# A change to a kernel

A Trainium2 kernel in raw Bass. Each change is traced through the code before it is run; then its result is given, and at the end why.

## The inputs

The reference program's inputs, by name, type and shape:

~~~text
L0_attn_x: float32 [1, 2048, 256]
L0_attn_Wq: float32 [256, 256]
L0_attn_bq: float32 [256]
L0_attn_Wk: float32 [256, 64]
L0_attn_bk: float32 [64]
L0_attn_Wv: float32 [256, 64]
L0_attn_bv: float32 [64]
L0_attn_Wo: float32 [256, 256]
L0_attn_bo: float32 [256]
L0_attn_alpha: float32 [16]
L0_ffn_w_gate_up: float32 [2048, 256]
L0_ffn_w_proj: float32 [256, 1024]
~~~

## The kernel

This version passes the check below. Parts that the changes do not touch are left out, as marked.

~~~python
import concourse.bass as bass
from concourse import mybir
from contextlib import ExitStack
import numpy as np
T, C = 2048, 256
HEADS, GROUPS, D = 16, 4, 16
RATIO = HEADS // GROUPS
F = 4 * C
BLK = 128
NBLK = T // BLK
CH = 512
NCH = T // CH
BPC = CH // BLK
KV = GROUPS * D
QK = C + KV
QKV = C + 2 * KV
QKH = HEADS + GROUPS
PARTS = 6
SPLIT = PARTS * D
ROWS = SPLIT + 3
HSTR = 100
LAG = 2
T_LEFT = [10, 8, 6, 4, 2]
PRING = 3
GW = 64
WPIECE = 512
WCOLS = (2 * F // 128) * C + (C // 128) * F
NPIECE = WCOLS // WPIECE
GU_PIECES = (2 * F // 128) * C // WPIECE
PIECE_PASS = [(2, 0), (2, 1), (2, 2)] + [(3, 0)] * 3 + [(3, 1)] * 3 + [(3, 2)] * 3
BOUND_OK = 40.0
TURN_AHEAD = [[1], []] + [[2, 3]] + [[p + 1] for p in range(3, NBLK // 2 - 1)] + [[]]
def attention_plan():
# ... lines 34 to 36 left out
    for n, (c, i, sb) in enumerate(steps):
        first.setdefault(c, n)
    last0 = first[1] - 1
    for n, (c, i, sb) in enumerate(steps):
# ... lines 41 to 47 left out
        elif 0 < c < NCH - 1:
            left = first[c + 1] - 1 - n
            if left in T_LEFT:
                plan.append(("T", c + 1, T_LEFT.index(left)))
        if c > 0 and n == first[c] + 15:
            plan.append(("O", c - 1))
        if c == NCH - 1 and n in (first[c] + 56, first[c] + 58, first[c] + 60):
            plan.append(("W", (n - first[c] - 56) // 2))
    for n in range(len(steps) - LAG, len(steps)):
        plan.append(("V", n))
    return steps, plan
def layer_kernel(nc, x_d, wq_d, bq_d, wk_d, bk_d, wv_d, bv_d, wo_d, bo_d, alpha_d, wgu_d, wp_d,
                 cos_d, sin_d, out_d):
    f32, bf16, f16, i32 = mybir.dt.float32, mybir.dt.bfloat16, mybir.dt.float16, mybir.dt.int32
    ALU, ACT, AX = mybir.AluOpType, mybir.ActivationFunctionType, mybir.AxisListType
    steps, plan = attention_plan()
    NSTEP = len(steps)
    x_v = x_d.rearrange("a (n p) c -> p (a n) c", p=BLK)
    out_v = out_d.rearrange("a (n p) c -> p (a n) c", p=BLK)
    cos_v = cos_d.rearrange("(n p) d -> p n d", p=BLK)
    sin_v = sin_d.rearrange("(n p) d -> p n d", p=BLK)
    wgu_v = wgu_d.rearrange("(r p) c -> p r c", p=128)
    wp_v = wp_d.rearrange("(r p) c -> p r c", p=128)
    ctx = ExitStack()
    with ctx:
        def sb(name, shape, dt):
            return ctx.enter_context(nc.sbuf_tensor(name, shape, dt))
        def sem(name):
            return ctx.enter_context(nc.semaphore(name))
        x = sb("x", [128, NBLK, C], f32)
        xh = sb("xh", [128, 2, T], f16)
        xl = sb("xl", [128, 2, T], f16)
        wqkv = sb("wqkv", [128, 2, QKV], f32)
        wo = sb("wo", [128, 2, C], f32)
        bqkv = sb("bqkv", [128, QKV], f32)
        bo = sb("bo", [128, C], f32)
        alpha = sb("alpha", [128, HEADS], f32)
        cost = sb("cost", [128, NBLK, D], f32)
        sint = sb("sint", [128, NBLK, D], f32)
        qkv = sb("qkv", [128, NBLK * QKV], f32)
        qkv_v = qkv[:, :].rearrange("p (n c) -> p n c", c=QKV)
        wT = qkv[:, :].bitcast(bf16)
        wguT = wT[:, 0:2 * 2 * F].rearrange("p (a h) -> p a h", a=2)
        wpT = wT[:, 4 * F:4 * F + (F // 128) * C].rearrange("p (h c) -> p h c", c=C)
        vst = sb("vst", [128, NBLK, GROUPS, 2 * D], f32)
        qs = sb("qs", [128, BPC, QKH, HSTR], bf16)
        stacks = sb("stacks", [128, 3 * HEADS * CH], bf16)
        qst = stacks[:, 0:2 * HEADS * CH].rearrange("p (b h t) -> p b h t", b=2, h=HEADS)
        kst = stacks[:, 2 * HEADS * CH:3 * HEADS * CH].rearrange("p (g t) -> p g t", g=GROUPS)
        xT = stacks[:, HEADS * CH:2 * HEADS * CH].bitcast(f32).rearrange("p (a t) -> p a t", a=2)
        probs = sb("probs", [128, PRING * GROUPS * CH], f32)
        probs_v = probs[:, :].rearrange("p (r g t) -> p r g t", r=PRING, g=GROUPS)
        xn = probs[:, 0:NBLK * C].rearrange("p (n c) -> p n c", c=C)
        yraw = sb("yraw", [128, 2, CH], f32)
        ynum = sb("ynum", [128, 2, CH], f32)
        yden = sb("yden", [128, 2, CH], f32)
        ra = sb("ra", [128, BPC * QK], f32)
        rb = sb("rb", [128, BPC * QK], f32)
        w32 = sb("w32", [128, WPIECE], f32)
        wb = sb("wb", [128, WPIECE], bf16)
# ... lines 108 to 114 left out
        warm = sb("warm", [128, 1], f32)
        stats = sb("stats", [128, NBLK, 6], f32)
        mv = sb("mv", [128, NBLK, 2], f32)
        nmr = sb("nmr", [128, NBLK], f32)
# ... lines 119 to 126 left out
        gthn = sb("gthn", [128, WPIECE // GW], f32)
        ash = sb("ash", [128, HEADS], f32)
        amax = sb("amax", [128, 1], f32)
        bigf = sb("bigf", [128, 1], i32)
        NHT = F // 128
        HR = 6
        SS_BANK = 1
        DLAG = 4
# ... lines 135 to 137 left out
        pp = ctx.enter_context(nc.psum_tensor("pp", [128, 8, 512], f32))
        def pair(slot):
            return pp[:, 2 * slot:2 * slot + 2, :]
        def pair16(slot):
            return pair(slot).rearrange("p b t -> p (b t)").bitcast(bf16)
        def acc(i):
            return pp[:, 6 + i % 2, :]
        x_in = [sem(f"x_in{c}") for c in range(NCH)]
        wqkv_in, small_in, wo_in, w_in = sem("wqkv_in"), sem("small_in"), sem("wo_in"), sem("w_in")
        ones_ready, const_ready = sem("ones_ready"), sem("const_ready")
        pool_step = sem("pool_step")
        dve_step = sem("dve_step")
        rstd_ready = sem("rstd_ready")
        xn_dve, xn_ready = sem("xn_dve"), sem("xn_ready")
        xT_psum = sem("xT_psum")
        xT_ready = sem("xT_ready")
        xh_ready = sem("xh_ready")
        xl_ready = sem("xl_ready")
        qkv_psum = sem("qkv_psum")
        qkv_ready = sem("qkv_ready")
        v_ready = sem("v_ready")
        qk_biased = sem("qk_biased")
        stack_ready = sem("stack_ready")
        turned = sem("turned")
        turned_out = sem("turned_out")
        turned_out_act = sem("turned_out_act")
        scores_ready = sem("scores_ready")
        probs_ready = sem("probs_ready")
        masked = sem("masked")
        values_done = sem("values_done")
        acc_out = sem("acc_out")
        y_in = [sem("y_in0"), sem("y_in1")]
        y_ready = sem("y_ready")
        o_psum, o_out = sem("o_psum"), sem("o_out")
        xbo_ready = sem("xbo_ready")
        w_cast = sem("w_cast")
        w_quant = sem("w_quant")
# ... lines 175 to 191 left out
        BY_ACT = [("T", c, k) for c in (0, 1) for k in (1, 3)]
# ... lines 193 to 208 left out
        SLOT = {u: k % 3 for k, (u, _) in enumerate(users)}
        FREED = {u: (users[k - 3][1] if k >= 3 else None) for k, (u, _) in enumerate(users)}
        MASKED = {}
# ... lines 212 to 214 left out
        LASTV = {}
        for n, (c, i, s) in enumerate(steps):
            LASTV[(c, i)] = n
        NT = 5
        PIECES = {(c, i): [] for c in range(NCH) for i in range(RATIO)}
        for k in range(NPIECE):
            PIECES[PIECE_PASS[k]].append(k)
        def offset(n):
            c, _, s = steps[n]
            return max(0, (s - BPC * c) * BLK)
        def turn_out(copy, c, k, src):
            if k == 0:
                return copy(kst[0:ROWS, :, CH * c:CH * (c + 1)].rearrange("p g (n t) -> p n g t", n=BPC),
                            src[0:ROWS, :].rearrange("p (n g t) -> p n g t", n=BPC, g=GROUPS))
            tb = k - 1
            return copy(qst[0:ROWS, c % 2, :, BLK * tb:BLK * (tb + 1)], src[0:ROWS, :].rearrange("p (h t) -> p h t", h=HEADS))
        @block.sync
        def _(sp):
            for c in range(NCH):
                sp.dma_start(x[:, BPC * c:BPC * (c + 1), :], x_v[:, BPC * c:BPC * (c + 1), :]).then_inc(x_in[c], 16)
            for u in range(2):
                for t in range(2):
                    i = 2 * t + u
                    sp.dma_start(wo[64 * u:64 * u + 64, t, :],
                                 wo_d.rearrange("(g i d) n -> i g d n", i=RATIO, d=D)[i]).then_inc(wo_in, 16)
            def load_weights(k):
                if k < GU_PIECES:
                    src = wgu_v[:, 2 * k:2 * k + 2, :]
                    dst = w32[:, :].rearrange("p (r c) -> p r c", c=C)
                else:
                    j = k - GU_PIECES
                    src = wp_v[:, j // 2, (j % 2) * WPIECE:(j % 2 + 1) * WPIECE]
                    dst = w32[:, :]
                sp.dma_start(dst, src).then_inc(w_in, 16)
            load_weights(0)
            for c in range(NCH):
                for i in range(RATIO):
                    for k in PIECES[(c, i)]:
                        if k + 1 < NPIECE:
                            sp.wait_ge(w_cast, k + 1)
                            load_weights(k + 1)
                    sp.wait_ge(acc_out, RATIO * c + i + 1)
                    if i == 0 and c:
                        sp.wait_ge(o_psum, c)
                    half = slice(64 * (i % 2), 64 * (i % 2) + 64)
                    sp.dma_start(ynum[half, i // 2, :], yraw[0:128:2, i % 2, :]).then_inc(y_in[i % 2], 16)
                    sp.dma_start(yden[half, i // 2, :], yraw[1:128:2, i % 2, :]).then_inc(y_in[i % 2], 16)
            for c in range(NCH):
                sp.wait_ge(final_ready, c + 1)
                sp.dma_start(out_v[:, BPC * c:BPC * (c + 1), :], x[:, BPC * c:BPC * (c + 1), :]).then_inc(out_done, 16)
            sp.wait_ge(out_done, 16 * NCH)
        @block.gpsimd
        def _(pool):
            steps_done = [0]
            def link(ins):
                steps_done[0] += 1
                ins.then_inc(pool_step, 1)
                pool.wait_ge(pool_step, steps_done[0])
            nc.gpsimd.memset(ones[:], 1.0).then_inc(ones_ready, 1)
            link(nc.gpsimd.memset(identf[:], 0.0))
            link(nc.gpsimd.affine_select(out=identf[:], in_=identf[:], compare_op=ALU.not_equal, fill=1.0, base=0,
                                         pattern=[[-1, 128]], channel_multiplier=1))
            nc.gpsimd.tensor_copy(identb[:], identf[:])
            link(nc.gpsimd.memset(upneg[:], 0.0))
            nc.gpsimd.affine_select(out=upneg[:], in_=upneg[:], compare_op=ALU.is_ge, fill=-3e38, base=0,
                                    pattern=[[-1, 128]], channel_multiplier=1)
            nc.gpsimd.memset(qs[:, :, HEADS:QKH, SPLIT:ROWS], 1.0)
            nc.gpsimd.memset(vst[:, :, :, 1:2 * D:2], 1.0).then_inc(const_ready, 1)
            for c in range(1, NCH):
                pool.wait_ge(rstd_ready, 2 if c == 1 else 3)
                for b in range(BPC * c, BPC * (c + 1)):
                    nc.gpsimd.tensor_scalar(xn[:, b, :], x[:, b, :], rstd[:, b:b + 1], nmr[:, b:b + 1],
                                            ALU.mult, ALU.add).then_inc(xn_ready, 1)
            pool.wait_ge(small_in, 16 * 7)
            for c in range(NCH):
                pool.wait_ge(qkv_ready, BPC * (c + 1))
                nc.gpsimd.tensor_tensor(
                    vst[:, BPC * c:BPC * (c + 1), :, 0:2 * D:2],
                    qkv_v[:, BPC * c:BPC * (c + 1), QK:QKV].rearrange("p n (g d) -> p n g d", g=GROUPS),
                    bqkv[:, None, QK:QKV].broadcast_to([128, BPC, KV]).rearrange("p n (g d) -> p n g d", g=GROUPS),
                    ALU.add).then_inc(v_ready, 1)
            for c in range(1, NCH):
                rows = qkv_v[:, BPC * c:BPC * (c + 1), 0:QK]
                nc.gpsimd.tensor_tensor(rows, rows, bqkv[:, None, 0:QK].broadcast_to([128, BPC, QK]),
                                        ALU.add).then_inc(qk_biased, 1)
            for c in range(NCH):
                cols = slice(CH * c, CH * (c + 1))
                pool.wait_ge(xh_ready, CH // (2 * BLK) * (c + 1))
                nc.gpsimd.tensor_tensor(xl[:, :, cols], xT[:, :, cols], xh[:, :, cols], ALU.subtract).then_inc(xl_ready, 1)
            for n, (c, i, s) in enumerate(steps):
                if n in MASKED:
                    off = offset(n)
                    for p in range(2):
                        pool.wait_ge(probs_ready, 2 * n + p + 1)
                        v = probs_v[:, n % PRING, 2 * p:2 * p + 2, off:off + BLK]
                        nc.gpsimd.affine_select(out=v, in_=v, compare_op=ALU.is_ge, fill=0.0, base=0,
                                                pattern=[[0, 2], [1, BLK]], channel_multiplier=-1).then_inc(masked, 1)
                if s == BPC * c + BPC - 1 and i == 0:
                    nc.gpsimd.tensor_tensor(x[:, BPC * c:BPC * (c + 1), :], x[:, BPC * c:BPC * (c + 1), :],
                                            bo[:, None, :].broadcast_to([128, BPC, C]), ALU.add).then_inc(xbo_ready, 1)
            for n in range(NCH * NHT):
                c, ht = divmod(n, NHT)
                pool.wait_ge(sq_ready, n + 1)
                if ht == 0:
                    if c >= 2:
                        pool.wait_ge(ss_psum, c - 1)
                    nc.gpsimd.tensor_copy(ssum[:, c % 2, :], sq[:, n % 2, :]).then_inc(ssum_ready, 1)
                else:
                    pool.wait_ge(ssum_ready, n)
                    nc.gpsimd.tensor_tensor(ssum[:, c % 2, :], ssum[:, c % 2, :], sq[:, n % 2, :],
                                            ALU.add).then_inc(ssum_ready, 1)
        @block.scalar
        def _(act):
            act.dma_start(wqkv[:, :, 0:C], wq_d.rearrange("(a p) n -> p a n", p=128)).then_inc(wqkv_in, 16)
            act.dma_start(wqkv[:, :, C:QK], wk_d.rearrange("(a p) n -> p a n", p=128)).then_inc(wqkv_in, 16)
            act.dma_start(wqkv[:, :, QK:QKV], wv_d.rearrange("(a p) n -> p a n", p=128)).then_inc(wqkv_in, 16)
            for dst, src, w in ((bqkv[:, 0:C], bq_d, C), (bqkv[:, C:QK], bk_d, KV), (bqkv[:, QK:QKV], bv_d, KV),
                                (bo[:, :], bo_d, C), (alpha[:, :], alpha_d, HEADS)):
                act.dma_start(dst, src[None, :].broadcast_to([128, w])).then_inc(small_in, 16)
            act.dma_start(cost[:, :, :], cos_v).then_inc(small_in, 16)
            act.dma_start(sint[:, :, :], sin_v).then_inc(small_in, 16)
            act.wait_ge(ones_ready, 1)
            nc.scalar.activation(warm[:, :], ones[:, :], ACT.Exp)
            def x_turned(pb):
                act.wait_ge(xT_psum, pb + 1)
                src = pp[:, pb % 2, :].rearrange("p (a t) -> p a t", a=2)
                cols = slice(2 * BLK * pb, 2 * BLK * (pb + 1))
                nc.scalar.copy(xT[:, :, cols], src).then_inc(xT_ready, 1)
                nc.scalar.copy(xh[:, :, cols], src).then_inc(xh_ready, 1)
            x_turned(0)
            for pb in range(NBLK // 2):
                for p in TURN_AHEAD[pb]:
                    x_turned(p)
                for b in (2 * pb, 2 * pb + 1):
                    act.wait_ge(qkv_psum, b + 1)
                    nc.scalar.copy(qkv_v[:, b, :], pp[:, 2 + b % 4, 0:QKV]).then_inc(qkv_ready, 1)
            def share_turned(c):
                for e in BY_ACT:
                    if e[1] == c:
                        if c == 1:
                            act.wait_ge(xl_ready, NCH)
                        act.wait_ge(turned, NT * c + e[2] + 1)
                        turn_out(nc.scalar.copy, c, e[2], pair16(SLOT[e])).then_inc(turned_out_act, 1)
            share_turned(0)
            for n in range(NSTEP):
# ... lines 360 to 362 left out
                if n >= PRING:
                    act.wait_ge(values_done, n - PRING + 1)
                for p in range(2):
                    act.wait_ge(scores_ready, 2 * n + p + 1)
                    nc.scalar.activation(probs_v[:, n % PRING, 2 * p:2 * p + 2, off:CH],
                                         pair(SLOT[("S", n, p)])[:, :, off:CH], ACT.Exp).then_inc(probs_ready, 1)
            act.wait_ge(values_done, NSTEP)
            N = NCH * NHT
            for n in range(N + 2):
                if n < N:
                    act.wait_ge(gate_psum, n + 1)
                    if n >= 2:
                        act.wait_ge(h_ready, n - 1)
                    nc.scalar.activation(silu[:, n % 2, :], pp[:, 2 * (n % 2), :], ACT.Silu).then_inc(silu_ready, 1)
                if 1 <= n <= N:
                    m = n - 1
                    act.wait_ge(h_ready, m + 1)
                    if m >= HR:
                        act.wait_ge(down_done, m - HR + 1)
                    nc.scalar.copy(hparts[:, m % HR, 0, :], hbuf[:, m % 3, :]).then_inc(h1_ready, 1)
                    if m >= 2:
                        act.wait_ge(ssum_ready, m - 1)
                    nc.scalar.activation(sq[:, m % 2, :], hbuf[:, m % 3, :], ACT.Square).then_inc(sq_ready, 1)
                if n >= 2:
                    m = n - 2
                    act.wait_ge(res_ready, m + 1)
                    nc.scalar.copy(hparts[:, m % HR, 1, :], res[:, m % 3, :]).then_inc(h2_ready, 1)
        @block.vector
        def _(dve):
            count = [0]
            def link(ins):
                count[0] += 1
                ins.then_inc(dve_step, 1)
                dve.wait_ge(dve_step, count[0])
            def rsqrt(y, v, a, b):
                link(nc.vector.tensor_single_scalar(b.bitcast(i32), v.bitcast(i32), 1, ALU.logical_shift_right))
                link(nc.vector.tensor_scalar(y.bitcast(i32), b.bitcast(i32), -1.0, float(0x5f3759df), ALU.mult, ALU.add))
                for _ in range(3):
                    link(nc.vector.tensor_tensor(a, y, y, ALU.mult))
                    link(nc.vector.scalar_tensor_tensor(out=b, in0=a, scalar=-0.5, in1=v, op0=ALU.mult, op1=ALU.mult))
                    link(nc.vector.scalar_tensor_tensor(out=y, in0=b, scalar=1.5, in1=y, op0=ALU.add, op1=ALU.mult))
            def statistics(b0, b1):
                for c in range(b0 // BPC, b1 // BPC):
                    dve.wait_ge(x_in[c], 16)
                    for b in range(BPC * c, BPC * (c + 1)):
                        ins = nc.vector.bn_stats(stats[:, b, :], x[:, b, :])
                link(ins)
                for b in range(b0, b1):
                    ins = nc.vector.bn_aggr(mv[:, b, :], stats[:, b, :])
                link(ins)
                link(nc.vector.tensor_scalar(n2[:, b0:b1], mv[:, b0:b1, 1], 1e-5, None, ALU.add))
                rsqrt(rstd[:, b0:b1], n2[:, b0:b1], nva[:, b0:b1], nvb[:, b0:b1])
                nc.vector.scalar_tensor_tensor(out=nmr[:, b0:b1], in0=mv[:, b0:b1, 0], scalar=-1.0, in1=rstd[:, b0:b1],
                                               op0=ALU.mult, op1=ALU.mult).then_inc(rstd_ready, 1)
            def guard():
                link(nc.vector.scalar_tensor_tensor(out=ash[:, :], in0=alpha[:, :], scalar=-1.0, in1=alpha[:, :],
                                                    op0=ALU.mult, op1=ALU.min))
                link(nc.vector.tensor_reduce(amax[:, :], ash[:, :], AX.X, ALU.min))
                nc.vector.tensor_scalar(bigf[:, :], amax[:, :], -BOUND_OK, None, ALU.is_lt).then_inc(big_ready, 1)
                nc.vector.memset(gsum[:, :], 0.0).then_inc(rm_done, 1)
                d = [qs[:, :, 0:HEADS, SPLIT + k] for k in range(3)]
                rest = nva[:, 0:BPC * HEADS].rearrange("p (n h) -> p n h", n=BPC)
                full = ash[:, None, :].broadcast_to([128, BPC, HEADS])
                link(nc.vector.tensor_copy(d[0], full))
                link(nc.vector.tensor_tensor(rest, full, d[0], ALU.subtract))
                link(nc.vector.tensor_copy(d[1], rest))
                link(nc.vector.tensor_tensor(d[2], rest, d[1], ALU.subtract))
            NH = BPC * QKH
            def heads(t):
                return t[:, :].rearrange("p (n h d) -> p n h d", n=BPC, d=D)
            def flat(t):
                return t[:, :].rearrange("p (h d) -> p h d", d=D)
            def rope_a(c):
                rows = qkv_v[:, BPC * c:BPC * (c + 1), 0:QK]
                ra_n, rb_n = (t[:, :].rearrange("p (n c) -> p n c", n=BPC) for t in (ra, rb))
                if c == 0:
                    for b in range(BPC):
                        dve.wait_ge(qkv_ready, b + 1)
                        link(nc.vector.tensor_tensor(rows[:, b], rows[:, b], bqkv[:, 0:QK], ALU.add))
                        link(nc.vector.tensor_tensor(rb_n[:, b], rows[:, b], rows[:, b], ALU.mult))
                        link(nc.vector.tensor_reduce(n2[:, QKH * b:QKH * (b + 1)], flat(rb)[:, QKH * b:QKH * (b + 1)],
                                                     AX.X, ALU.add))
                else:
                    dve.wait_ge(qk_biased, c)
                    link(nc.vector.tensor_tensor(rb_n, rows, rows, ALU.mult))
                    link(nc.vector.tensor_reduce(n2[:, 0:NH], flat(rb), AX.X, ALU.add))
                link(nc.vector.tensor_scalar(nvy[:, :], n2[:, :], 1e-30, None, ALU.max))
                root = rb[:, 0:NH]
                rsqrt(root, nvy[:, :], nva[:, :], nvb[:, :])
                link(nc.vector.tensor_tensor(nva[:, :], n2[:, :], root, ALU.mult))
                link(nc.vector.tensor_scalar(nvb[:, :], nva[:, :], 1e-6, None, ALU.add))
                link(nc.vector.reciprocal(n2[:, :], nvb[:, :]))
                n2q = n2[:, :].rearrange("p (n h) -> p n h", n=BPC)[:, :, 0:HEADS]
                link(nc.vector.tensor_tensor(n2q, n2q, alpha[:, None, :].broadcast_to([128, BPC, HEADS]), ALU.mult))
                link(nc.vector.tensor_tensor(heads(ra), rows.rearrange("p n (h d) -> p n h d", d=D),
                                             n2[:, :].rearrange("p (n h) -> p n h", n=BPC)[:, :, :, None].broadcast_to(
                                                 [128, BPC, QKH, D]), ALU.mult))
            def rope_b(c):
                b0 = BPC * c
                for tb in range(BPC):
                    sw = heads(ra)[:, tb].rearrange("p h (e o) -> p h e o", o=2)[:, :, :, ::-1]
                    ins = nc.vector.tensor_tensor(
                        heads(rb)[:, tb].rearrange("p h (e o) -> p h e o", o=2), sw,
                        sint[:, b0 + tb, :].rearrange("p (e o) -> p e o", o=2)[:, None, :, :].broadcast_to([128, QKH, D // 2, 2]),
                        ALU.mult)
                link(ins)
                link(nc.vector.tensor_tensor(heads(ra), heads(ra),
                                             cost[:, b0:b0 + BPC, None, :].broadcast_to([128, BPC, QKH, D]), ALU.mult))
                link(nc.vector.tensor_tensor(ra[:, :], ra[:, :], rb[:, :], ALU.add))
            def rope_c(c):
                if c:
                    dve.wait_ge(turned, NT * c)
                def slots(h0, h1, first, last, stride=1):
                    s = qs[:, :, h0:h1, 0:SPLIT].rearrange("p n h (s d) -> p n h s d", d=D)
                    return [s[:, :, :, k, :] for k in range(first, last + 1, stride)]
                val, rest = heads(ra), heads(rb)
                q, k = slice(0, HEADS), slice(HEADS, QKH)
                q1, q2, q3 = slots(0, HEADS, 0, 2), slots(0, HEADS, 3, 4), slots(0, HEADS, 5, 5)
                k1, k2, k3 = slots(HEADS, QKH, 1, 5, 2), slots(HEADS, QKH, 2, 4, 2), slots(HEADS, QKH, 0, 0)
                nc.vector.tensor_copy(q1[0], val[:, :, q, :])
                link(nc.vector.tensor_copy(k1[0], val[:, :, k, :]))
                nc.vector.tensor_tensor(rest[:, :, q, :], val[:, :, q, :], q1[0], ALU.subtract)
                link(nc.vector.tensor_tensor(rest[:, :, k, :], val[:, :, k, :], k1[0], ALU.subtract))
                nc.vector.tensor_copy(q2[0], rest[:, :, q, :])
                link(nc.vector.tensor_copy(k2[0], rest[:, :, k, :]))
                nc.vector.tensor_tensor(q3[0], rest[:, :, q, :], q2[0], ALU.subtract)
                nc.vector.tensor_tensor(k3[0], rest[:, :, k, :], k2[0], ALU.subtract)
                for d, s in ((q1[1], q1[0]), (q1[2], q1[0]), (q2[1], q2[0]), (k1[1], k1[0]), (k1[2], k1[0]), (k2[1], k2[0])):
                    ins = nc.vector.tensor_copy(d, s)
                ins.then_inc(stack_ready, 1)
            def quantise(k):
                G = WPIECE // GW
                dve.wait_ge(w_in, 16 * (k + 1))
                if k:
                    dve.wait_ge(w_quant, k)
                def g3(t):
                    return t.rearrange("p (g w) -> p g w", w=GW)
                nc.vector.tensor_copy(wb[:, :], w32[:, :]).then_inc(w_cast, 1)
                dve.wait_ge(w_cast, k + 1)
                link(nc.vector.tensor_reduce(gsum[:, :], g3(wb[:, :]), AX.X, ALU.add, apply_absolute_value=True))
                link(nc.vector.tensor_scalar(gsc[:, :], gsum[:, :], 1.0 / GW, None, ALU.mult))
                link(nc.vector.tensor_scalar(gsc[:, :], gsc[:, :], 1e-8, None, ALU.max))
                link(nc.vector.tensor_scalar(gthr[:, :], gsc[:, :], 257.0 / 512.0, None, ALU.mult))
                link(nc.vector.tensor_scalar(gthn[:, :], gthr[:, :], -1.0, None, ALU.mult))
                nc.vector.tensor_tensor(g3(wpos[:, :]), g3(wb[:, :]), gthr[:, :, None].broadcast_to([128, G, GW]), ALU.is_gt)
                link(nc.vector.tensor_tensor(g3(wneg[:, :]), g3(wb[:, :]), gthn[:, :, None].broadcast_to([128, G, GW]), ALU.is_lt))
                link(nc.vector.tensor_tensor(wpos[:, :], wpos[:, :], wneg[:, :], ALU.subtract))
                link(nc.vector.tensor_tensor(g3(wpos[:, :]), g3(wpos[:, :]), gsc[:, :, None].broadcast_to([128, G, GW]), ALU.mult))
                link(nc.vector.tensor_tensor(wneg[:, :], wpos[:, :], wb[:, :], ALU.subtract))
                nc.vector.tensor_tensor(wq[:, WPIECE * k:WPIECE * (k + 1)], wb[:, :], wneg[:, :], ALU.add).then_inc(w_quant, 1)
            def normalise(c, t):
                for k in range(2):
                    dve.wait_ge(y_in[k], 64 * c + 32 * (t + 1))
                link(nc.vector.reciprocal(yden[:, t, :], yden[:, t, :]))
                nc.vector.tensor_tensor(ynum[:, t, :], ynum[:, t, :], yden[:, t, :], ALU.mult).then_inc(y_ready, 1)
            def row_maxima(c):
# ... lines 519 to 524 left out
                with nc.vector.Fori(0, GROUPS) as g:
                    with nc.vector.Fori(0, RATIO) as i:
                        for tb in range(BPC):
# ... lines 528 to 531 left out
                            def then(ins):
                                ins.then_inc(rm_step, 1)
                                dve.wait_ge(rm_step, done.pop(0))
                            dve.wait_ge(rm_scores, g * (RATIO * BPC) + i * BPC + (base + tb + 1))
                            then(nc.vector.tensor_tensor(rb[:, 0:BLK], s[:, width - BLK:width], upneg[:, :], ALU.add))
                            then(nc.vector.tensor_reduce(m[:, 0:1], rb[:, 0:BLK], AX.X, ALU.max, negate=True))
                            if width > BLK:
                                then(nc.vector.tensor_reduce(m[:, 1:2], s[:, 0:width - BLK], AX.X, ALU.max, negate=True))
                                nc.vector.tensor_tensor(m[:, 0:1], m[:, 0:1], m[:, 1:2], ALU.min).then_inc(rm_done, 1)
                            else:
                                nc.vector.tensor_copy(m[:, 2:3], m[:, 0:1]).then_inc(rm_done, 1)
                            dve.wait_ge(rm_done, g * (RATIO * BPC) + i * BPC + (base + tb + 2))
                            then(nc.vector.tensor_copy(parts[:, 0:1], m[:, 0:1]))
                            then(nc.vector.tensor_tensor(m[:, 1:2], m[:, 0:1], parts[:, 0:1], ALU.subtract))
                            then(nc.vector.tensor_copy(parts[:, 1:2], m[:, 1:2]))
                            then(nc.vector.tensor_tensor(parts[:, 2:3], m[:, 1:2], parts[:, 1:2], ALU.subtract))
                            nc.vector.tensor_copy(qs[:, tb, bass.ds(g * RATIO + i, 1), SPLIT:ROWS],
                                                  parts[:, None, :]).then_inc(rm_written, 1)
                            dve.wait_ge(rm_written, g * (RATIO * BPC) + i * BPC + (base + tb + 1))
                for tb in range(BPC):
                    dve.wait_ge(rm_turned, BPC * c + tb + 1)
                    turn_out(nc.vector.tensor_copy, c, tb + 1, pair16(2)).then_inc(rm_turned_out, 1)
            def inverse_rms(c):
                dve.wait_ge(ss_psum, c + 1)
                msq, inv, a, b = n2[:, 0:BPC], nvy[:, 0:BPC], nva[:, 0:BPC], nvb[:, 0:BPC]
                nc.vector.tensor_scalar(msq, pp[:, SS_BANK, 0:BPC], 1.0 / F, float(np.finfo(np.float32).eps),
                                        ALU.mult, ALU.add).then_inc(ss_out, 1)
                dve.wait_ge(ss_out, c + 1)
                rsqrt(inv, msq, a, b)
            def final(c):
                dve.wait_ge(down_done, NHT * (c + 1))
                for tb in range(BPC):
                    xb = x[:, BPC * c + tb, :]
                    ins = nc.vector.scalar_tensor_tensor(out=xb, in0=pp[:, 4 + tb, 0:C], scalar=nvy[:, tb:tb + 1],
                                                         in1=xb, op0=ALU.mult, op1=ALU.add)
                ins.then_inc(final_ready, 1)
            statistics(0, BPC)
            dve.wait_ge(rstd_ready, 1)
            for b in range(BPC):
                nc.vector.tensor_scalar(xn[:, b, :], x[:, b, :], rstd[:, b:b + 1], nmr[:, b:b + 1],
                                        ALU.mult, ALU.add).then_inc(xn_dve, 1)
            statistics(BPC, 2 * BPC)
            dve.wait_ge(small_in, 16 * 7)
            guard()
            statistics(2 * BPC, NBLK)
            dve.wait_ge(const_ready, 1)
            rope_a(0)
            rope_b(0)
            rope_c(0)
            big = nc.vector.value_load(bigf[0:1, 0:1], min_val=0, max_val=1)
            for e in plan:
                if e[0] == "T":
                    _, c, k = e
                    if c == 1 and k == 0:
                        dve.wait_ge(xl_ready, NCH)
                    if e not in BY_ACT:
                        dve.wait_ge(turned, NT * c + k + 1)
                        turn_out(nc.vector.tensor_copy, c, k, pair16(SLOT[e])).then_inc(turned_out, 1)
                elif e[0] == "R":
                    c = e[1]
                    with nc.vector.If(big > 0):
                        row_maxima(c)
                elif e[0] == "S":
                    if e[1] == 0:
                        rope_a(1)
                elif e[0] == "O":
                    c = e[1]
                    dve.wait_ge(xbo_ready, c + 1)
                    dve.wait_ge(o_psum, c + 1)
                    rows = x[:, BPC * c:BPC * (c + 1), :]
                    nc.vector.tensor_tensor(rows, pair(SLOT[e]).rearrange("p b (n c) -> p (b n) c", c=C), rows,
                                            ALU.add).then_inc(o_out, 1)
                elif e[0] == "W":
                    u = e[1]
                    dve.wait_ge(w_turned, u + 1)
                    src = pair16(SLOT[e])
                    if u < 2:
                        ins = nc.vector.tensor_copy(wguT[:, :, F * u:F * (u + 1)], src.rearrange("p (a h) -> p a h", a=2))
                    else:
                        ins = nc.vector.tensor_copy(wpT[:, :, :], src.rearrange("p (h c) -> p h c", c=C))
                    ins.then_inc(w_turned_out, 1)
                elif e[0] == "V":
                    n = e[1]
                    c, i, s = steps[n]
                    if n == LASTV[(c, i)]:
                        dve.wait_ge(values_done, n + 1)
                        p = RATIO * c + i
                        if p >= 2:
                            dve.wait_ge(y_in[i % 2], 32 * (p // 2))
                        nc.vector.tensor_copy(yraw[:, i % 2, :], acc(i)).then_inc(acc_out, 1)
                        if c + 1 < NCH and i == 0:
                            rope_b(c + 1)
                        if c + 1 < NCH and i == 1:
                            rope_c(c + 1)
                        if i == 2:
                            normalise(c, 0)
                        if i == RATIO - 1 and c + 2 < NCH:
                            rope_a(c + 2)
                        if i == RATIO - 1:
                            normalise(c, 1)
                        for k in PIECES.get((c, i + 1) if i < RATIO - 1 else (c + 1, 0), []):
                            quantise(k)
            dve.wait_ge(o_psum, NCH)
            dve.wait_ge(xbo_ready, NCH)
            rows = x[:, BPC * (NCH - 1):NBLK, :]
            nc.vector.tensor_tensor(rows, pair(2).rearrange("p b (n c) -> p (b n) c", c=C), rows,
                                    ALU.add).then_inc(o_out, 1)
            N = NCH * NHT
            for n in range(N + 3):
                if n % NHT == 2 and n > NHT:
                    inverse_rms(n // NHT - 1)
                if n < N:
                    dve.wait_ge(silu_ready, n + 1)
                    dve.wait_ge(up_psum, n + 1)
                    if n >= 3:
                        dve.wait_ge(sq_ready, n - 2)
                        dve.wait_ge(res_ready, n - 2)
                    nc.vector.tensor_tensor(hbuf[:, n % 3, :], silu[:, n % 2, :], pp[:, 2 * (n % 2) + 1, :],
                                            ALU.mult).then_inc(h_ready, 1)
                if 1 <= n <= N:
# ... lines 652 to 655 left out
                    nc.vector.tensor_tensor(res[:, m % 3, :], hbuf[:, m % 3, :], hparts[:, m % HR, 0, :],
                                            ALU.subtract).then_inc(res_ready, 1)
                if n >= 3:
                    m = n - 3
                    dve.wait_ge(h2_ready, m + 1)
                    nc.vector.tensor_tensor(hparts[:, m % HR, 2, :], res[:, m % 3, :], hparts[:, m % HR, 1, :],
                                            ALU.subtract).then_inc(h3_ready, 1)
                if n % NHT == 3 and n > NHT and n < N:
                    final(n // NHT - 1)
            final(NCH - 1)
        @block.tensor
        def _(pe):
            mm = nc.tensor.matmul
            def x_turn(pb):
                if pb >= 2:
                    pe.wait_ge(xh_ready, pb - 1)
                if 2 * pb < BPC:
                    pe.wait_ge(xn_dve, 2 * pb + 2)
                else:
                    pe.wait_ge(xn_ready, 2 * pb + 2 - BPC)
                for a in range(2):
                    for b in range(2):
                        ins = nc.tensor.transpose(pp[:, pb % 2, (2 * a + b) * BLK:(2 * a + b + 1) * BLK],
                                                  xn[:, 2 * pb + b, 128 * a:128 * (a + 1)], identf[:, :])
                ins.then_inc(xT_psum, 1)
            pe.wait_ge(const_ready, 1)
            x_turn(0)
            pe.wait_ge(wqkv_in, 48)
            for pb in range(NBLK // 2):
                for p in TURN_AHEAD[pb]:
                    x_turn(p)
                pe.wait_ge(xT_ready, pb + 1)
                for b in (2 * pb, 2 * pb + 1):
                    if b >= 4:
                        pe.wait_ge(qkv_ready, b - 3)
                    for a in range(2):
                        ins = mm(pp[:, 2 + b % 4, 0:QKV], xT[:, a, BLK * b:BLK * (b + 1)], wqkv[:, a, :],
                                 start=a == 0, stop=a == 1)
                    ins.then_inc(qkv_psum, 1)
            pe.wait_ge(big_ready, 1)
            big = nc.tensor.value_load(bigf[0:1, 0:1], min_val=0, max_val=1)
            def turn(c, k, dst):
                for h in range(HEADS):
                    src = qs[:, h // GROUPS, HEADS + h % GROUPS, 0:ROWS] if k == 0 else qs[:, k - 1, h, 0:ROWS]
                    ins = nc.tensor.transpose(dst[0:ROWS, BLK * h:BLK * (h + 1)], src, identb[:, :])
                return ins
            def row_scores(c):
                base = c * HEADS * BPC
                with nc.tensor.Fori(0, GROUPS) as g:
                    with nc.tensor.Fori(0, RATIO) as i:
                        for tb in range(BPC):
                            width = CH * c + BLK * (tb + 1)
                            pe.wait_ge(rm_done, g * (RATIO * BPC) + i * BPC + (base + tb + 1))
                            for k in range(0, width, 512):
                                w = min(512, width - k)
                                ins = mm(pp[:, k // 512, 0:w],
                                         stacks[0:SPLIT, bass.ds((g * RATIO + i) * CH + ((c % 2) * HEADS * CH + BLK * tb), BLK)],
                                         stacks[0:SPLIT, bass.ds(g * T + (2 * HEADS * CH + k), w)],
                                         start=True, stop=True)
                            ins.then_inc(rm_scores, 1)
                pe.wait_ge(rm_written, base + HEADS * BPC)
                for tb in range(BPC):
                    if tb:
                        pe.wait_ge(rm_turned_out, BPC * c + tb)
                    turn(c, tb + 1, pair16(2)).then_inc(rm_turned, 1)
                pe.wait_ge(rm_turned_out, BPC * (c + 1))
            def out_projection(c, dst):
                pe.wait_ge(wo_in, 64)
                pe.wait_ge(y_ready, 2 * (c + 1))
                for tb in range(BPC):
                    for t in range(2):
                        ins = mm(dst[:, tb // 2, C * (tb % 2):C * (tb % 2 + 1)], ynum[:, t, BLK * tb:BLK * (tb + 1)],
                                 wo[:, t, :], start=t == 0, stop=t == 1)
                ins.then_inc(o_psum, 1)
            pe.wait_ge(xh_ready, NBLK // 2)
            pe.wait_ge(qkv_ready, NBLK)
            for e in plan:
                kind = e[0]
# ... lines 734 to 740 left out
                elif kind == "R":
                    c = e[1]
                    pe.wait_ge(turned_out, sum(e not in BY_ACT for e in plan if e[0] == "T" and e[1] <= c))
                    if c < 2:
                        pe.wait_ge(turned_out_act, 2 * (c + 1))
# ... lines 746 to 763 left out
                elif kind == "V":
# ... lines 765 to 767 left out
                    if s == 0:
                        if i == 0:
                            pe.wait_ge(v_ready, c + 1)
                        if RATIO * c + i >= 2:
                            pe.wait_ge(acc_out, RATIO * c + i - 1)
                    if n in MASKED:
                        pe.wait_ge(masked, MASKED[n])
# ... lines 775 to 798 left out
            def sum_squares(c):
                pe.wait_ge(ssum_ready, NHT * (c + 1))
                for tb in range(BPC):
                    ins = mm(pp[:, SS_BANK, tb:tb + 1], ssum[:, c % 2, BLK * tb:BLK * (tb + 1)], ones[:, :],
                             start=True, stop=True)
                ins.then_inc(ss_psum, 1)
# ... lines 805 to 821 left out
            def down(n):
                c, ht = divmod(n, NHT)
                if n == 0:
                    pe.wait_ge(acc_out, RATIO * NCH)
                    pe.wait_ge(o_out, NCH)
                elif ht == 0:
# ... lines 828 to 844 left out
_INS = ["x", "Wq", "bq", "Wk", "bk", "Wv", "bv", "Wo", "bo", "alpha"]
def _rope_tables(np):
    f32 = np.float32
    inv = f32(1) / np.power(f32(10000), np.arange(0, D, 2, dtype=f32) / f32(D))
    freq = np.arange(T, dtype=f32)[:, None] * inv[None, :]
    cos, sin = np.cos(freq).astype(f32), np.sin(freq).astype(f32)
    return np.repeat(cos, 2, axis=1), np.stack([-sin, sin], axis=-1).reshape(T, D)
def kernel(**inputs):
# ... lines 853 to 860 left out
    for name, a in [(n, inputs[n]) for n in names] + [("cos", cos), ("sin", sin)]:
        a = _np.ascontiguousarray(a)
        arrays[f"in_{name}_dram"] = a
        args.append(nc.dram_tensor(f"in_{name}_dram", a.shape, _mybir.dt.from_np(a.dtype), kind="ExternalInput").ap())
    out = nc.dram_tensor("out_0_dram", (1, T, C), _mybir.dt.float32, kind="ExternalOutput").ap()
# ... lines 866 to 869 left out
~~~

## The check

Each version is built for the chip and then run in the instruction-level simulator with its race detector on. The run must end, and the outputs must be finite and agree with the reference within bounds. A version can fail by a data race, a semaphore race, a deadlock, NaN or inf, wrong values, a read of memory that it has not written, or a refusal by the build. The simulator fills memory that was never written with NaN and refuses most reads of bytes that still belong to an earlier tile.

## Change 1, to the kernel above

~~~diff
--- before.py
+++ after.py
@@ -80,6 +80,8 @@
         wqkv = sb("wqkv", [128, 2, QKV], f32)
         wo = sb("wo", [128, 2, C], f32)
         bqkv = sb("bqkv", [128, QKV], f32)
+        brow = sb("brow", [128, QKV], bf16)
+        bsel = sb("bsel", [128, 128], bf16)
         bo = sb("bo", [128, C], f32)
         alpha = sb("alpha", [128, HEADS], f32)
         cost = sb("cost", [128, NBLK, D], f32)
@@ -156,7 +158,7 @@
         qkv_psum = sem("qkv_psum")
         qkv_ready = sem("qkv_ready")
         v_ready = sem("v_ready")
-        qk_biased = sem("qk_biased")
+        bias_in, bias_ready = sem("bias_in"), sem("bias_ready")
         stack_ready = sem("stack_ready")
         turned = sem("turned")
         turned_out = sem("turned_out")
@@ -278,26 +280,28 @@
             link(nc.gpsimd.memset(upneg[:], 0.0))
             nc.gpsimd.affine_select(out=upneg[:], in_=upneg[:], compare_op=ALU.is_ge, fill=-3e38, base=0,
                                     pattern=[[-1, 128]], channel_multiplier=1)
+            link(nc.gpsimd.memset(bsel[:], 0.0))
+            for k in range(3):
+                nc.gpsimd.memset(bsel[32 * k:32 * k + 1, :], 1.0)
+            pool.wait_ge(bias_in, 16 * 3)
+            link(nc.gpsimd.tensor_copy(brow[0:96, :], bqkv[0:96, :]))
+            link(nc.gpsimd.tensor_tensor(bqkv[32:64, :], bqkv[32:64, :], brow[32:64, :], ALU.subtract))
+            link(nc.gpsimd.tensor_tensor(bqkv[64:96, :], bqkv[64:96, :], brow[64:96, :], ALU.subtract))
+            link(nc.gpsimd.tensor_copy(brow[32:64, :], bqkv[32:64, :]))
+            link(nc.gpsimd.tensor_copy(brow[64:96, :], bqkv[64:96, :]))
+            nc.gpsimd.tensor_tensor(brow[64:96, :], bqkv[64:96, :], brow[64:96, :], ALU.subtract).then_inc(bias_ready, 1)
             nc.gpsimd.memset(qs[:, :, HEADS:QKH, SPLIT:ROWS], 1.0)
             nc.gpsimd.memset(vst[:, :, :, 1:2 * D:2], 1.0).then_inc(const_ready, 1)
             for c in range(1, NCH):
-                pool.wait_ge(rstd_ready, 2 if c == 1 else 3)
+                pool.wait_ge(rstd_ready, 2)
                 for b in range(BPC * c, BPC * (c + 1)):
                     nc.gpsimd.tensor_scalar(xn[:, b, :], x[:, b, :], rstd[:, b:b + 1], nmr[:, b:b + 1],
                                             ALU.mult, ALU.add).then_inc(xn_ready, 1)
-            pool.wait_ge(small_in, 16 * 7)
             for c in range(NCH):
                 pool.wait_ge(qkv_ready, BPC * (c + 1))
-                nc.gpsimd.tensor_tensor(
+                nc.gpsimd.tensor_copy(
                     vst[:, BPC * c:BPC * (c + 1), :, 0:2 * D:2],
-                    qkv_v[:, BPC * c:BPC * (c + 1), QK:QKV].rearrange("p n (g d) -> p n g d", g=GROUPS),
-                    bqkv[:, None, QK:QKV].broadcast_to([128, BPC, KV]).rearrange("p n (g d) -> p n g d", g=GROUPS),
-                    ALU.add).then_inc(v_ready, 1)
-            for c in range(1, NCH):
-                rows = qkv_v[:, BPC * c:BPC * (c + 1), 0:QK]
-                nc.gpsimd.tensor_tensor(rows, rows, bqkv[:, None, 0:QK].broadcast_to([128, BPC, QK]),
-                                        ALU.add).then_inc(qk_biased, 1)
-            for c in range(NCH):
+                    qkv_v[:, BPC * c:BPC * (c + 1), QK:QKV].rearrange("p n (g d) -> p n g d", g=GROUPS)).then_inc(v_ready, 1)
                 cols = slice(CH * c, CH * (c + 1))
                 pool.wait_ge(xh_ready, CH // (2 * BLK) * (c + 1))
                 nc.gpsimd.tensor_tensor(xl[:, :, cols], xT[:, :, cols], xh[:, :, cols], ALU.subtract).then_inc(xl_ready, 1)
@@ -325,11 +329,12 @@
                                             ALU.add).then_inc(ssum_ready, 1)
         @block.scalar
         def _(act):
+            for dst, src, w in ((bqkv[:, 0:C], bq_d, C), (bqkv[:, C:QK], bk_d, KV), (bqkv[:, QK:QKV], bv_d, KV)):
+                act.dma_start(dst, src[None, :].broadcast_to([128, w])).then_inc(bias_in, 16)
             act.dma_start(wqkv[:, :, 0:C], wq_d.rearrange("(a p) n -> p a n", p=128)).then_inc(wqkv_in, 16)
             act.dma_start(wqkv[:, :, C:QK], wk_d.rearrange("(a p) n -> p a n", p=128)).then_inc(wqkv_in, 16)
             act.dma_start(wqkv[:, :, QK:QKV], wv_d.rearrange("(a p) n -> p a n", p=128)).then_inc(wqkv_in, 16)
-            for dst, src, w in ((bqkv[:, 0:C], bq_d, C), (bqkv[:, C:QK], bk_d, KV), (bqkv[:, QK:QKV], bv_d, KV),
-                                (bo[:, :], bo_d, C), (alpha[:, :], alpha_d, HEADS)):
+            for dst, src, w in ((bo[:, :], bo_d, C), (alpha[:, :], alpha_d, HEADS)):
                 act.dma_start(dst, src[None, :].broadcast_to([128, w])).then_inc(small_in, 16)
             act.dma_start(cost[:, :, :], cos_v).then_inc(small_in, 16)
             act.dma_start(sint[:, :, :], sin_v).then_inc(small_in, 16)
@@ -438,12 +443,11 @@
                 if c == 0:
                     for b in range(BPC):
                         dve.wait_ge(qkv_ready, b + 1)
-                        link(nc.vector.tensor_tensor(rows[:, b], rows[:, b], bqkv[:, 0:QK], ALU.add))
                         link(nc.vector.tensor_tensor(rb_n[:, b], rows[:, b], rows[:, b], ALU.mult))
                         link(nc.vector.tensor_reduce(n2[:, QKH * b:QKH * (b + 1)], flat(rb)[:, QKH * b:QKH * (b + 1)],
                                                      AX.X, ALU.add))
                 else:
-                    dve.wait_ge(qk_biased, c)
+                    dve.wait_ge(qkv_ready, BPC * (c + 1))
                     link(nc.vector.tensor_tensor(rb_n, rows, rows, ALU.mult))
                     link(nc.vector.tensor_reduce(n2[:, 0:NH], flat(rb), AX.X, ALU.add))
                 link(nc.vector.tensor_scalar(nvy[:, :], n2[:, :], 1e-30, None, ALU.max))
@@ -570,10 +574,9 @@
             for b in range(BPC):
                 nc.vector.tensor_scalar(xn[:, b, :], x[:, b, :], rstd[:, b:b + 1], nmr[:, b:b + 1],
                                         ALU.mult, ALU.add).then_inc(xn_dve, 1)
-            statistics(BPC, 2 * BPC)
-            dve.wait_ge(small_in, 16 * 7)
+            statistics(BPC, NBLK)
+            dve.wait_ge(small_in, 16 * 4)
             guard()
-            statistics(2 * BPC, NBLK)
             dve.wait_ge(const_ready, 1)
             rope_a(0)
             rope_b(0)
@@ -587,6 +590,10 @@
                     if e not in BY_ACT:
                         dve.wait_ge(turned, NT * c + k + 1)
                         turn_out(nc.vector.tensor_copy, c, k, pair16(SLOT[e])).then_inc(turned_out, 1)
+                    if c == 1 and k == NT - 1:
+                        normalise(0, 0)
+                        normalise(0, 1)
+                        rope_a(2)
                 elif e[0] == "R":
                     c = e[1]
                     with nc.vector.If(big > 0):
@@ -623,11 +630,11 @@
                             rope_b(c + 1)
                         if c + 1 < NCH and i == 1:
                             rope_c(c + 1)
-                        if i == 2:
+                        if i == 2 and c:
                             normalise(c, 0)
-                        if i == RATIO - 1 and c + 2 < NCH:
+                        if i == RATIO - 1 and 0 < c < NCH - 2:
                             rope_a(c + 2)
-                        if i == RATIO - 1:
+                        if i == RATIO - 1 and c:
                             normalise(c, 1)
                         for k in PIECES.get((c, i + 1) if i < RATIO - 1 else (c + 1, 0), []):
                             quantise(k)
@@ -689,8 +696,11 @@
                     if b >= 4:
                         pe.wait_ge(qkv_ready, b - 3)
                     for a in range(2):
-                        ins = mm(pp[:, 2 + b % 4, 0:QKV], xT[:, a, BLK * b:BLK * (b + 1)], wqkv[:, a, :],
-                                 start=a == 0, stop=a == 1)
+                        mm(pp[:, 2 + b % 4, 0:QKV], xT[:, a, BLK * b:BLK * (b + 1)], wqkv[:, a, :],
+                           start=a == 0, stop=False)
+                    if b == 0:
+                        pe.wait_ge(bias_ready, 1)
+                    ins = mm(pp[:, 2 + b % 4, 0:QKV], bsel[0:65, :], brow[0:65, :], start=False, stop=True)
                     ins.then_inc(qkv_psum, 1)
             pe.wait_ge(big_ready, 1)
             big = nc.tensor.value_load(bigf[0:1, 0:1], min_val=0, max_val=1)
~~~

### Trace

1. The hunks in order.
- SBUF: adds `brow` [128, 384] bf16 and `bsel` [128, 128] bf16.
- Semaphores: `qk_biased` goes; `bias_in` and `bias_ready` come.
- Pool: memsets of `bsel`, a wait on `bias_in`, a three-part split of `bqkv` into `brow`; the `rstd_ready` wait becomes 2; the `small_in` wait and the `qk_biased` loop go; V becomes a copy; the `xl` loop merges into the V loop.
- Act: three bias DMAs move first, onto `bias_in`; `small_in` keeps four DMAs.
- `rope_a`: the bias add goes; for c > 0 the wait is on `qkv_ready`.
- DVE start: two `statistics` calls; `small_in` wait 64.
- DVE plan: `normalise(0, 0)`, `normalise(0, 1)`, `rope_a(2)` move to ("T", 1, 4); the "V" conditions exclude c = 0.
- PE: a third matmul `bsel`·`brow` into banks 2 to 5, with a `bias_ready` wait at b = 0.

2. Space. Growth is 768 + 256 = 1024 bytes per partition. The large buffers in bytes: x 16384, xh and xl 16384, wqkv 3072, wo 2048, bqkv 1536, bo 1024, cost and sint 2048, qkv 24576, vst 8192, qs 16000, stacks 49152, probs 24576, yraw, ynum and yden 12288, ra and rb 10240, w32 and wb 3072. That is 190592. Further allocations are left out, so the total cannot be formed and the sum stops here.

3. `bsel`. `link(nc.gpsimd.memset(bsel[:], 0.0))` waits for completion, so the three row memsets on partitions 0, 32 and 64 follow it in order. They carry no `then_inc`. Are they ordered before PE's read of `bsel[0:65, :]`? Linked instructions on the same queue follow, and `bias_ready` is incremented later still. The Trainium skill, "GPSIMD Engine Reference", states that an instruction completes only when all eight cores have signalled, and that each core takes instructions in turn. Each memset covers different bytes. The ordering towards PE holds through the linked `tensor_copy` and `bias_ready`.

4. The split, line by line, for the quadrants it touches.
- L1: linked copy, `brow[0:96] = bf16(bqkv[0:96])`, after `pool.wait_ge(bias_in, 16 * 3)`. Three DMAs of 16 give 48, the full count, so all of `bqkv` has landed.
- L2, L3: linked; `bqkv[32:64]` and `bqkv[64:96]` become r1 = b − hi.
- L4: linked; `brow[32:64] = bf16(r1)` = mid.
- L5: linked; `brow[64:96] = bf16(r1)` = mid.
- L6: `brow[64:96] = bf16(r1 − mid)` = lo, in place, then `bias_ready`.
Every read of a prior write has a `pool_step` wait between. Both inputs start on the same partition in each instruction, at 0, 32 or 64. The matmul takes rows 0, 32 and 64 with weight 1: hi + mid + lo, which is the bias to about 24 bits. Rows 0 to 64 of `brow` are all written by L1, so 0 × NaN cannot arise. Rows 96 and up are never read. No later reader of `bqkv` remains in the printed code, so overwriting it is harmless.

5. The accumulation group. For block b, bank 2 + b % 4: `start=True`, then two matmuls with `start=False`, the last with `stop=True`. The output is 128 partitions × 384 fp32 columns, within one bank. Both operands of the third matmul are bf16 and start at partition 0 with K = 65. Could the 65-row matmul count as a different row tile writing the same bank? It starts at row 0 and exceeds 64 rows, so it takes the same full tile. Whether fp32 and bf16 matmuls may share one group, the Trainium skill does not say; accumulation is fp32 in PSUM for both. `qkv_psum` is now incremented by the third matmul, and matmuls complete in program order per the Trainium skill, "PSUM — Partial Sum Buffer".

6. Startup liveness. `const_ready` now sits behind `bias_in`, which act's first three DMAs raise with no wait. `ones_ready` comes before. PE waits for `const_ready` first, so `bias_ready` is already 1 at b = 0. No cycle forms.

7. `rstd_ready`. `statistics(0, 4)` raises it to 1 and `statistics(4, 16)` to 2. Pool waits for 2 for c = 1, 2, 3, which covers `rstd` and `nmr` columns 4 to 15. Scratch slices `n2[:, 4:16]` fit inside the 80 columns that `rope_a` uses. `guard` then writes `nva[:, 0:64]` after the linked `rsqrt`; the unlinked `nmr` instruction reads only `mv` and `rstd`. `small_in` receives bo, alpha, cos, sin = 64, the full count.

8. The removed `pool.wait_ge(small_in, 16 * 7)`. It also guarded pool's later read of `bo` in the `xbo_ready` add. Is `bo` still ordered before that read? The add comes at s = 4c + 3, i = 0, which for c = 0 is the diagonal key block at step 3. Every step of chunk 0 lies on or within the diagonal range, and the masking there waits on `probs_ready`. That chain runs act Exp ← `scores_ready` ← PE ← `big_ready` ← DVE `guard`, which follows `dve.wait_ge(small_in, 16 * 4)`. The lines that fill `MASKED` are left out. Separately from them, pool's V loop waits on `qkv_ready` 16, which does not pass through `guard`, so the cover rests on the masking wait; causal attention puts it ahead of the first add.

9. The merged pool loop. For c: wait `qkv_ready` 4(c + 1), copy the even columns of `vst`, wait `xh_ready` 2(c + 1), write `xl`. Act raises `xh_ready` for pb 2c + 1 before it copies blocks 4c + 2 and 4c + 3, so the second wait is already met. `xT` is read before `xl_ready` reaches 4, and the `qst` slot 1 writers still wait on `xl_ready, NCH`. `qkv` is later overwritten as `wT`; PE's `v_ready` wait for chunk 3 precedes those "W" events at first[3] + 56.

10. `rope_a(c)` for c = 1, 2, 3 waits `qkv_ready` 8, 12, 16, the rows it reads, and nothing writes them afterwards. Coverage of calls: `rope_a(1)` at S 0, `rope_a(2)` at ("T", 1, 4), `rope_a(3)` at c = 1, i = 3 since 0 < 1 < 2. `rope_b(2)` runs at chunk 1, i = 0, after ("T", 1, 4). `ra` is free by then because `rope_c(1)` ran at chunk 0, i = 1.

11. The moved `normalise(0, t)`. It waits `y_in[k]` ≥ 32, then ≥ 64. The value 64 on `y_in[1]` needs SP's DMAs for i = 3, which need `acc_out` 4, which DVE itself raises at the last "V" of chunk 0. If ("T", 1, 4) precedes that "V" in the plan, DVE waits on itself. The lines that place chunk 1's turns are left out; the printed branch covers only c > 0, and the separate `last0` and `BY_ACT` handling indicates a placement at the chunk boundary. With LAG = 2 the last "V" of chunk 0 may fall up to two steps after its last "S". This ordering is not settled by printed lines.

12. A semaphore question in the same place. The wait for 32 now comes when `y_in[0]` may already be heading to 64. Can i = 2's increments meet it? SP issues i = 2 only after `acc_out` 3, which follows `dve.wait_ge(y_in[i % 2], 32 * (p // 2))` = 32 at p = 2. The value 32 is therefore reached by the first pair alone; p = 3 does the same for `y_in[1]`. For chunk 1, SP waits `o_psum` 1, which follows `y_ready` 2, so `ynum` and `yden` are not overwritten early and 64 is unambiguous.

13. Weighing. No fault follows from the printed lines. The open risks, in order of meeting: SBUF space or the mixed-dtype group at build, the `bo` read in step 8, and the self-wait in step 11. The riskiest new printed access is PE's read of `bsel` and `brow`, closed by `pe.wait_ge(bias_ready, 1)` behind the linked chain. The forecast is a pass, with a deadlock the likeliest alternative.

Verdict before the run: it passes the check (chance of passing: 62 in 100).

### Result

The version failed with a data race.

~~~text
RaceCondition: Serialization hazard (Pool instruction with Q7 core 0 writing SBUF partitions 32-47 then Pool instruction with Q7 core 2 writing SBUF partitions 32-47): the earlier instruction is Pool instruction #14 and engine Pool is only synchronized with Pool instructions through #12 when the current instruction issues; two Q7 cores both reading, or both writing, the same 16 SBUF partitions at the same time can corrupt data and hang the Pool engine (seen on trn2 hardware). Make the Pool engine wait for the earlier instruction's completion before it issues the current one.
Earlier instruction:
I-161 :  PL Memset out=[dt.bfloat16@bsel_set+4096:[[128, 1], [1, 128]]] mode=Const constant=16256 
Current instruction:
I-164 :  PL TensorCopy wait:S[bias_in]>=48 out=[dt.bfloat16@brow_set:[[384, 96], [1, 384]]] in=[dt.float32@bqkv_set:[[384, 96], [1, 384]]]  update:S[pool_step]++1
~~~

## Trying a fix

The message names two Pool writes to partitions 32-47. The earlier is the memset at `bsel_set+4096`: 4096 / 128 = partition 32, so k = 1. Cores are counted from the operand's start partition, so core 0 serves 32-47 there. The current one, `brow[0:96, :]`, starts at 0 and gives 32-47 to core 2. The `bsel[:]` link synchronizes through #12; the row memsets are unlinked, and `bias_in` counts only DMAs. The tiles differ, but the partitions are shared. The added unlinked row memsets set this off. A repair needs a completion wait before the core mapping changes; linking each memset supplies it. The last split line repeats the slip: cores 0 and 1 write `brow[64:96, :]`, then the full `qs` memset gives 64-95 to cores 4 and 5. Waiting on `bias_ready` mends that.

~~~diff
--- before.py
+++ after.py
@@ -283,5 +283,5 @@
             link(nc.gpsimd.memset(bsel[:], 0.0))
             for k in range(3):
-                nc.gpsimd.memset(bsel[32 * k:32 * k + 1, :], 1.0)
+                link(nc.gpsimd.memset(bsel[32 * k:32 * k + 1, :], 1.0))
             pool.wait_ge(bias_in, 16 * 3)
             link(nc.gpsimd.tensor_copy(brow[0:96, :], bqkv[0:96, :]))
@@ -291,4 +291,5 @@
             link(nc.gpsimd.tensor_copy(brow[64:96, :], bqkv[64:96, :]))
             nc.gpsimd.tensor_tensor(brow[64:96, :], bqkv[64:96, :], brow[64:96, :], ALU.subtract).then_inc(bias_ready, 1)
+            pool.wait_ge(bias_ready, 1)
             nc.gpsimd.memset(qs[:, :, HEADS:QKH, SPLIT:ROWS], 1.0)
             nc.gpsimd.memset(vst[:, :, :, 1:2 * D:2], 1.0).then_inc(const_ready, 1)
~~~

Each row memset now completes before the next Pool instruction, and the last split instruction before the `qs` memset; the other shifted instructions were already linked. `link` counts its own steps, and `bias_ready` is raised by the instruction just ahead of its wait, so neither wait can block. No bytes are added. The main remaining risk is the moved `normalise(0, 1)`: a deadlock if ("T", 1, 4) precedes chunk 0's last "V" in the left-out plan lines. A pass is likelier. Chance of passing: 75 in 100.

The patched version passed the check.

The run confirms that the added waits remove the reported hazard; the patched version was not run on a chip. It also ends the deadlock worry about ("T", 1, 4), which rested on left-out plan lines. The patch cures the fault. Linking the k = 0 memset may be more order than needed: core 0 serves partition 0 in the copy too. The `bias_ready` hunk was not tested alone.

## Why change 1 failed

The rule comes from the message: two Q7 cores must not both write, or both read, the same 16 partitions at once, whatever tensors they touch. Before the change, the printed unlinked Pool memsets spanned all 128 partitions from partition 0, so no group of partitions changed core. The added waits are all on completion. The message reports corruption and hangs on trn2.

The trace in hindsight. Step 3 went wrong: "Each memset covers different bytes. The ordering towards PE holds through the linked `tensor_copy` and `bias_ready`." It tested the order towards PE and took unlinked Pool neighbours on different bytes to be safe. It cited the GPSIMD page for completion and passed over that page's warning that consecutive Pool instructions are no barrier between Q7 cores. The cue was in the printed code: start partitions 0, 32 and 64 without a link, then a write over partitions 0 to 95. The linked subtracts at 32 and 64 just below were a second cue.

Step 4 checked read-after-write waits inside the split and never looked at the `qs` memset after its unlinked last instruction. Step 13's "No fault follows from the printed lines" is false. Its other risks (space, mixed dtypes, `bo`, the self-wait) concern lines that the repair leaves unchanged, and the patched version passed the check. Step 10's "nothing writes them afterwards" is too wide: the "W" copies into `wguT` and `wpT` later overwrite the rows of chunk 1 in `qkv`. They run on DVE after `rope_a(1)` has read those rows, so no fault comes of it.

To carry over. When a change lets two GpSimd compute instructions with different start partitions both write, or both read, the same 16 partitions, check that a wait covering the earlier one's completion stands before the later one, even when the tensors differ. A wait that counts only DMA loads issued with no wait before them, as the one on `bias_in` does, does not provide it.
